# Rotary attention with gated context adapter and top-two expert layer

A Trainium2 kernel in raw Bass, and a series of changes to it. Each change is traced through the code, then its result is given.

The kernel handles 32 batches of 128 rows in a software pipeline written as one instruction stream per engine: `first` fills it, `step` works on several neighbouring batches at once, and `last` drains it. SP loads inputs, PE runs projections, transposes, scores and value products, Act evacuates PSUM and takes exponentials, and DVE and Pool do rotation, norms, maxima, residuals and routing. Operands are split into f16 high and low parts, and `project` adds three of the four cross terms in one PSUM bank. The banks `ma[0]`, `ma[1]`, `md[0]` and `md[1]` are reused by many stages of this pipeline, and inside it nothing but explicit semaphore counts, most of them expressed as `Event.at(batch, k)`, orders one engine against another. A second phase gathers rows by expert, runs the gated expert products and adds the weighted results to the output.

## The inputs

The reference program's inputs, by name, type and shape:

~~~text
x: float32 [32, 128, 512]
ctx_2048: float32 [32, 128, 512]
mask_Bx1xSxS_fk0: float32 [32, 1, 128, 128]
L0_xattn_Wq: float32 [512, 512]
L0_xattn_Wk: float32 [512, 512]
L0_xattn_Wv: float32 [512, 512]
L0_xattn_Wo: float32 [512, 512]
L0_xattn_gate: float32 [1, 32, 1, 1]
L0_ffn_router_w: float32 [8, 512]
L0_ffn_w1: float32 [8, 704, 512]
L0_ffn_w2: float32 [8, 512, 352]
~~~

## The kernel

This version passes the check below. Parts that the changes do not touch are left out, as marked.

~~~python
from contextlib import ExitStack
import numpy as np
import concourse.bass as bass
from concourse import mybir
F32, F32R, F16 = mybir.dt.float32, mybir.dt.float32r, mybir.dt.float16
BF16, I32, U32 = mybir.dt.bfloat16, mybir.dt.int32, mybir.dt.uint32
ALU, ACT, AX = mybir.AluOpType, mybir.ActivationFunctionType, mybir.AxisListType
P = 128
NB = 32
T = NB * P
D = 512
NC_ = D // P
NH = 32
HD = D // NH
NE = 8
F = 352
FCH = [(0, 128), (128, 128), (256, 96)]
WS = 64.0
YS = 16.0
EPS = 1e-5
PAIRS = NH // 2
GROUPS = NH // 4
VW = HD + 1
LB = 4
SLOTS = 2 * T // P + NE - 1
TAB = 16
TERMS = ((0, 0), (0, 1), (1, 0))
# ... lines 28 to 32 left out
    def shift(self, d):
        return Batch(self.it, self.off + d, self.unroll)
    def use(self, buffers):
        return self.unroll // buffers * self.it + self.off // buffers
class Event:
    def __init__(self, sem, per=1):
        self.sem, self.per = sem, per
    def at(self, batch, k=None):
        value = self.per * batch.n + (self.per if k is None else k)
        return max(value, 0) if isinstance(value, int) else value
class Loaded:
    def __init__(self, sems):
        self.sems = sems
    def sem(self, batch):
        return self.sems[batch.off % len(self.sems)]
    def at(self, batch):
        value = 16 * batch.use(len(self.sems)) + 16
        return max(value, 0) if isinstance(value, int) else value
def attention_phase(nc, ctx, dram, keep):
    def sb(name, shape, dt):
        return ctx.enter_context(nc.sbuf_tensor(name, shape, dt))
    def ps(name, shape, dt):
        return ctx.enter_context(nc.psum_tensor(name, shape, dt))
    def ev(name, per=1):
        return Event(keep["semaphores"].enter_context(nc.semaphore(name)), per)
    def ld(name, n):
        return Loaded([keep["semaphores"].enter_context(nc.semaphore(f"{name}{k}")) for k in range(n)])
# ... lines 60 to 75 left out
    cin = sb("cin", [P, D], F32)
    msk = sb("msk", [P, 2, P], F32)
    mskp = sb("mskp", [P, 2, 2, P], F32R)
    stat = sb("stat", [P, 2, 8], F32)
    mv = sb("mv", [P, 2, 4], F32)
    mhalf = sb("mhalf", [P, 1], F32)
    xcs = sb("xcs", [P, 2, D], F16)
    xT = sb("xT", [P, 2, NC_, P], F16)
    cT = sb("cT", [P, 2, NC_, P], F16)
    t1 = sb("t1", [P, D], F32)
    t2 = sb("t2", [P, D], F32)
    qs = sb("qs", [P, NH, 4, HD], F16)
    ks = sb("ks", [P, NH, 4, HD], F16)
# ... lines 89 to 125 left out
    ma = [ps(f"ma{k}", [P, 512], F32) for k in range(2)]
    md = [ps(f"md{k}", [P, 512], F32) for k in range(2)]
    sm = [bank[:, :].rearrange("p (a n) -> p a n", a=4) for bank in md]
    def half(bank):
        return bank[:, :].bitcast(F16).rearrange("p (a n) -> p a n", a=8)
    x_in, c_in, m_in, w_in = ld("x_in", 2), ld("c_in", 1), ld("m_in", 2), ld("w_in", 1)
    xr_in = ld("xr_in", 2)
    out_st, h2_st = ld("out_st", 1), ld("h2_st", 1)
    list_st, list_held = ev("list_st", 16 * NE), ev("list_held")
    const_in, wt_in = ld("const_in", 1), [ld(f"wt_in{k}", 1) for k in range(4)]
    pool_c, dve_c, act_c = ev("pool_c"), ev("dve_c"), ev("act_c")
    iot_d = ev("iot_d")
    wt_hi, wt_lo = ev("wt_hi"), ev("wt_lo")
    x_part = ev("x_part", 2)
    x_ve, x_rs, x_n = (ev(n) for n in ("x_ve", "x_rs", "x_n"))
    x_hi, x_lo, x_tp, x_T = ev("x_hi"), ev("x_lo"), ev("x_tp"), ev("x_T")
    c_hi, c_lo, c_tp, c_T = ev("c_hi"), ev("c_lo"), ev("c_tp"), ev("c_T")
    ak_p, av_p, q_p, k_p, v_p = (ev(n) for n in ("ak_p", "av_p", "q_p", "k_p", "v_p"))
    ak_hi, ak_lo, av_v, v_v = ev("ak_hi"), ev("ak_lo"), ev("av_v"), ev("v_v")
    q_t1, q_t2, q_r, q_hi, q_lo = (ev(n) for n in ("q_t1", "q_t2", "q_r", "q_hi", "q_lo"))
    k_t1, k_t2, k_r, k_hi, k_lo = (ev(n) for n in ("k_t1", "k_t2", "k_r", "k_hi", "k_lo"))
    m_hi, m_lo = ev("m_hi"), ev("m_lo")
    w_hi, w_lo = ev("w_hi"), ev("w_lo")
    stk_t, stk_o = ev("stk_t", GROUPS), ev("stk_o", GROUPS)
    s_pe, s_ad, s_own = ev("s_pe", GROUPS), ev("s_ad", GROUPS), ev("s_own", GROUPS)
    m_part, mp3, mp_t, m_T = ev("m_part", 4), ev("mp3"), ev("mp_t"), ev("m_T")
    t_pe, p_ex, av_pe, av_s = ev("t_pe", 2 * GROUPS), ev("p_ex", 2 * GROUPS), ev("av_pe", 2 * GROUPS), ev("av_s", 4)
    n_rc, n_rg, n_o1, n_o2, n_o = (ev(n) for n in ("n_rc", "n_rg", "n_o1", "n_o2", "n_o"))
    o_hi, o_lo, o_tp, o_T, o_p, x_2 = (ev(n) for n in ("o_hi", "o_lo", "o_tp", "o_T", "o_p", "x_2"))
# ... lines 155 to 179 left out
    def twice(t):
        return heads(t).unsqueeze(2).to_broadcast([P, NH, 2, HD])
    def slice_of(n, part):
        return w1s[:, bass.ds(n.n, 1), part, :].rearrange("p a n -> p (a n)")
    def m_bank():
        return md[0][:, :].bitcast(BF16)[:, 0:2 * P].rearrange(
            "p (a n) -> p a n", a=2)
    @block.sync
    def _(sp):
        def load_x(n):
            source = dram["x"](n)
            sp.wait_ge(x_n.sem, x_n.at(n.shift(-2)))
            sp.dma_start(xin[:, n.par, :], source).then_inc(x_in.sem(n), 16)
        def load_residual(n):
            source = dram["x"](n)
            sp.wait_ge(x_2.sem, x_2.at(n.shift(-2)))
            sp.dma_start(xres[:, n.par, :], source).then_inc(xr_in.sem(n), 16)
        def load_c(n):
            source = dram["ctx"](n)
            sp.wait_ge(c_lo.sem, c_lo.at(n.shift(-1)))
            sp.dma_start(cin[:, :], source).then_inc(c_in.sem(n), 16)
        def load_m(n):
            source = dram["mask"](n)
            sp.wait_ge(m_lo.sem, m_lo.at(n.shift(-2)))
            sp.wait_ge(s_own.sem, s_own.at(n.shift(-2)))
            sp.dma_start(msk[:, n.par, :], source).then_inc(m_in.sem(n), 16)
        def load_w(n):
            source = dram["w1"](n)
            sp.wait_ge(w_lo.sem, w_lo.at(n.shift(-1)))
            sp.dma_start(wst[:, :], source).then_inc(w_in.sem(n), 16)
        def store(n):
            out, h2 = dram["out"](n), dram["h2"](n)
            sp.wait_ge(x_2.sem, x_2.at(n))
            sp.dma_start(out, x2[:, :]).then_inc(out_st.sem(n), 16)
            sp.wait_ge(h_lo.sem, h_lo.at(n))
            sp.wait_ge(h_hi.sem, h_hi.at(n))
            sp.dma_start(h2, ohs[:, :, :].rearrange("p a n -> p (a n)")).then_inc(h2_st.sem(n), 16)
        for k, n in enumerate((0, 1, 2, 3)):
            stage = keep["stage"](n)
            sp.dma_start(stage, dram["w"][n]).then_inc(wt_in[n].sems[0], 16)
            if k == 0:
                load_c(A0)
                load_x(A0)
                load_m(A0)
                sp.dma_start(rope[:, :, :], dram["rope"]).then_inc(const_in.sems[0], 16)
                sp.dma_start(tg[:, :], dram["gate"].to_broadcast([P, NH])).then_inc(const_in.sems[0], 16)
                sp.dma_start(rwf[:, :, :], dram["router"]).then_inc(const_in.sems[0], 16)
        load_w(A0)
        load_x(A0.shift(1))
        def step(b, c, d, n, m):
            if m:
                load_x(m)
            if n:
                load_c(n)
                load_m(n)
            load_residual(b)
            if d:
                store(d)
            if n:
                load_w(n)
        def last(n):
            for used in (v_p, av_p):
                sp.wait_ge(used.sem, used.at(n))
            for e in range(len(keep["w2f"])):
                sp.dma_start(keep["w2f"][e][:, 0:2, :], dram["w2a"][e]).then_inc(keep["w2_in"][e], 16)
                sp.dma_start(keep["w2f"][e][0:96, 2, :], dram["w2b"][e]).then_inc(keep["w2_in"][e], 16)
            store(n)
        walk(sp, step, lambda b: None, last)
# ... lines 248 to 250 left out
    def _(pool):
        marks = [0]
        def const(ins):
            ins.then_inc(pool_c.sem, 1)
            marks[0] += 1
            pool.wait_ge(pool_c.sem, marks[0])
        const(pool.memset(mhalf[:, :], -0.5))
        const(pool.memset(held[:, 2:4], 1.0))
        const(pool.memset(identf[:, :], 1.0))
        const(pool.affine_select(out=identf[:, :], in_=identf[:, :], compare_op=ALU.is_equal, fill=0.0,
                                 base=0, pattern=[[-1, P]], channel_multiplier=1))
        const(pool.memset(vv[:, :, :, :, HD:VW], 1.0))
        const(pool.memset(qz[:, :, :, :], 0.0))
        const(pool.memset(ones[:, :], 1.0))
        const(pool.affine_select(out=tri[:, :], in_=ones[:, :], compare_op=ALU.is_gt, fill=0.0,
# ... lines 266 to 277 left out
        def stage_a(n):
            pool.wait_ge(x_ve.sem, x_ve.at(n))
            pool.tensor_tensor(mv[:, 0, 3:4], mv[:, 0, 2:3], mhalf[:, :], ALU.pow).then_inc(x_rs.sem, 1)
        def x_low(n):
            pool.wait_ge(x_hi.sem, x_hi.at(n))
            pool.tensor_tensor(xcs[:, 1, :], nat[:, :], xcs[:, 0, :], ALU.subtract).then_inc(x_lo.sem, 1)
        def rotate(n, e1, e2, er, eh, el, high, rest):
            pool.wait_ge(e1.sem, e1.at(n))
            pool.wait_ge(e2.sem, e2.at(n))
            pool.tensor_tensor(t1[:, :], t1[:, :], t2[:, :], ALU.add).then_inc(er.sem, 1)
            pool.wait_ge(eh.sem, eh.at(n))
            pool.wait_ge(er.sem, er.at(n))
            pool.tensor_tensor(rest, twice(t1), high, ALU.subtract).then_inc(el.sem, 1)
        def step(b, c, d, n, m):
            if d:
                own_out(d)
            w_slice(b)
            if n:
                rotate(n, q_t1, q_t2, q_r, q_hi, q_lo, qs[:, :, 0:2, :], qs[:, :, 2:4, :])
                rotate(n, k_t1, k_t2, k_r, k_hi, k_lo, ks[:, :, 0:4:2, :], ks[:, :, 1:4:2, :])
            if d:
                norm_h(d)
            if m:
                stage_a(m)
                x_low(m)
            if c:
                enter_lists(c)
        def w_slice(n):
            pool.wait_ge(w_hi.sem, w_hi.at(n))
            pool.tensor_tensor(slice_of(n, 1), wst[:, :], slice_of(n, 0),
                               ALU.subtract).then_inc(w_lo.sem, 1)
        def own_out(n):
            pool.wait_ge(n_rc.sem, n_rc.at(n))
            pool.tensor_tensor(avs[:, :, 0, 0:HD], avs[:, :, 0, 0:HD],
                               rc[:, :, 0:1].to_broadcast([P, NH, HD]), ALU.mult).then_inc(n_o1.sem, 1)
        def norm_h(n):
            pool.wait_ge(h_ve.sem, h_ve.at(n))
            pool.tensor_tensor(mv[:, 1, 3:4], mv[:, 1, 2:3], mhalf[:, :], ALU.pow).then_inc(h_rs.sem, 1)
        def enter_lists(n):
            pool.wait_ge(f_pos.sem, f_pos.at(n))
            pool.wait_ge(r_row.sem, r_row.at(n))
            pool.wait_ge(list_held.sem, list_held.at(n.shift(-1)))
            pool.tensor_tensor(held[:, 1:2], held[:, 2:3], held[:, 2:3], ALU.add).then_inc(list_held.sem, 1)
            for e in range(NE):
                pool.indirect_dma_start(
                    out=dram["lists"], out_offset=bass.IndirectOffsetOnAxis(ap=posi[:, e:e + 1], axis=0),
                    in_=row[:, e, :], in_offset=None).then_inc(list_st.sem, 16)
        def first(n):
            stage_a(n)
            rotate(n, q_t1, q_t2, q_r, q_hi, q_lo, qs[:, :, 0:2, :], qs[:, :, 2:4, :])
            rotate(n, k_t1, k_t2, k_r, k_hi, k_lo, ks[:, :, 0:4:2, :], ks[:, :, 1:4:2, :])
            stage_a(n.shift(1))
            x_low(n.shift(1))
        def last(n):
            pool.wait_ge(w_lo.sem, w_lo.at(n))
            pool.iota(iot, pattern=[[1, SLOTS]], base=0, channel_multiplier=0).then_inc(iot_d.sem, 1)
            own_out(n)
            norm_h(n)
            enter_lists(n.shift(-1))
            enter_lists(n)
# ... lines 338 to 340 left out
    def _(act):
        def x_high(n):
            act.wait_ge(x_n.sem, x_n.at(n))
            act.wait_ge(c_tp.sem, c_tp.at(n.shift(-1)))
            act.activation(xcs[:, 0, :], nat[:, :], ACT.Copy).then_inc(x_hi.sem, 1)
        def ctx_hi(n):
            act.wait_ge(c_in.sem(n), c_in.at(n))
            act.wait_ge(x_tp.sem, x_tp.at(n))
            act.activation(xcs[:, 0, :], cin[:, :], ACT.Copy).then_inc(c_hi.sem, 1)
        act.wait_ge(const_in.sem(A0), const_in.at(A0.shift(2)))
        act.activation(tg[:, :], tg[:, :], ACT.Tanh).then_inc(act_c.sem, 1)
        for k, n in enumerate((0, 1, 2, 3)):
            act.wait_ge(wt_in[n].sem(A0), wt_in[n].at(A0))
            act.activation(wts[n][:, :, 0, :], keep["stage"](n), ACT.Copy, scale=WS).then_inc(wt_hi.sem, 1)
            if k == 0:
                x_high(A0)
        act.wait_ge(const_in.sem(A0), const_in.at(A0.shift(2)))
        act.activation(rw[:, :, 0, :], rwf[:, :, :], ACT.Copy, scale=WS).then_inc(act_c.sem, 1)
        def x_turned(n):
            act.wait_ge(x_tp.sem, x_tp.at(n))
            act.wait_ge(v_p.sem, v_p.at(n.shift(-1)))
            act.activation(xT[:, :, :, :].rearrange("p a c n -> p (a c) n"), half(ma[0]),
                           ACT.Copy).then_inc(x_T.sem, 1)
        def ctx_turned(n):
            act.wait_ge(c_tp.sem, c_tp.at(n))
            act.wait_ge(av_p.sem, av_p.at(n.shift(-1)))
            act.activation(cT[:, :, :, :].rearrange("p a c n -> p (a c) n"), half(ma[0]),
                           ACT.Copy).then_inc(c_T.sem, 1)
        def ak_high(n):
            act.wait_ge(ak_p.sem, ak_p.at(n))
            act.wait_ge(stk_t.sem, stk_t.at(n.shift(-1)))
            act.activation(aks[:, :, 0:4:2, :], twice(ma[1]), ACT.Copy, scale=1 / WS).then_inc(ak_hi.sem, 1)
        def adapter_values(n):
            act.wait_ge(av_p.sem, av_p.at(n))
            act.wait_ge(av_pe.sem, av_pe.at(n.shift(-2)))
            act.activation(vv[:, n.par, 1, :, 0:HD], heads(ma[1]), ACT.Copy, scale=1 / WS).then_inc(av_v.sem, 1)
        def mask_hi(n):
            act.wait_ge(m_in.sem(n), m_in.at(n))
            act.wait_ge(t_pe.sem, t_pe.at(n.shift(-2)))
            act.activation(mskp[:, n.par, 0, :], msk[:, n.par, :], ACT.Copy).then_inc(m_hi.sem, 1)
        def q_high(n):
            act.wait_ge(q_r.sem, q_r.at(n))
            act.wait_ge(stk_t.sem, stk_t.at(n.shift(-1)))
            act.activation(qs[:, :, 0:2, :], twice(t1), ACT.Copy).then_inc(q_hi.sem, 1)
        def k_high(n):
            act.wait_ge(k_r.sem, k_r.at(n))
            act.wait_ge(stk_t.sem, stk_t.at(n.shift(-1)))
            act.activation(ks[:, :, 0:4:2, :], twice(t1), ACT.Copy).then_inc(k_hi.sem, 1)
        def own_values(n):
            act.wait_ge(v_p.sem, v_p.at(n))
            act.wait_ge(av_pe.sem, av_pe.at(n.shift(-2)))
            act.activation(vv[:, n.par, 0, :, 0:HD], heads(ma[0]), ACT.Copy, scale=1 / WS).then_inc(v_v.sem, 1)
        def stack_out(n, g):
            act.wait_ge(t_pe.sem, t_pe.at(n.shift(-1), 2 * g + 2))
            act.wait_ge(stk_t.sem, stk_t.at(n, g + 1))
            bank, pairs = half(ma[g % 2]), slice(2 * g, 2 * g + 2)
            for j in range(2):
                r = slice(64 * j, 64 * j + 64)
                act.activation(qz[r, pairs, j, :], bank[r, 0:2], ACT.Copy)
            keys = bank[:, 2:6].rearrange("p (k a) n -> p k a n", k=2)
            act.activation(kk[:, :, pairs, :], keys, ACT.Copy).then_inc(stk_o.sem, 1)
        def exps(n, u):
            path = u % 2
            act.wait_ge(t_pe.sem, t_pe.at(n, u + 1))
            act.wait_ge(av_pe.sem, av_pe.at(n, u - 1))
            act.activation(pr[:, path, :, :], st[path][:, :, :], ACT.Exp).then_inc(p_ex.sem, 1)
        def w_slice(n):
            act.wait_ge(w_in.sem(n), w_in.at(n))
            act.activation(slice_of(n, 0), wst[:, :], ACT.Copy, scale=WS)
            act.activation(wst[:, :], wst[:, :], ACT.Copy, scale=WS).then_inc(w_hi.sem, 1)
        def out_hi(n):
            act.wait_ge(n_o.sem, n_o.at(n))
            act.wait_ge(h_tp.sem, h_tp.at(n.shift(-1)))
            act.wait_ge(h2_st.sem(n.shift(-1)), h2_st.at(n.shift(-1)))
            act.activation(ohs[:, 0, :], nat[:, :], ACT.Copy).then_inc(o_hi.sem, 1)
        def out_T(n):
            act.wait_ge(o_tp.sem, o_tp.at(n))
            act.wait_ge(o_p.sem, o_p.at(n.shift(-1)))
            act.activation(oT[:, :, :, :].rearrange("p a c n -> p (a c) n"), half(md[0]),
                           ACT.Copy).then_inc(o_T.sem, 1)
        def h_high(n):
            act.wait_ge(h_n.sem, h_n.at(n))
            act.wait_ge(o_tp.sem, o_tp.at(n))
            act.activation(ohs[:, 0, :], nat[:, :], ACT.Copy).then_inc(h_hi.sem, 1)
        def h_transposed(n):
            act.wait_ge(h_tp.sem, h_tp.at(n))
            act.wait_ge(r_p.sem, r_p.at(n.shift(-1)))
            act.activation(hT[:, :, :, :].rearrange("p a c n -> p (a c) n"), half(md[0]), ACT.Copy).then_inc(h_T.sem, 1)
        def router_exp(n):
            act.wait_ge(r_gap.sem, r_gap.at(n))
            act.activation(gap[:, 1:2], gap[:, 0:1], ACT.Exp, scale=1 / WS).then_inc(r_ex.sem, 1)
        def step(b, c, d, n, m):
            for u in range(2 * GROUPS):
# ... lines 434 to 453 left out
                if u == 6 and n:
                    ak_high(n)
                if u == 7 and d:
                    h_transposed(d)
                if u == 11 and m:
                    x_high(m)
                if u >= 8 and n:
                    stack_out(n, u - 8)
            if n:
                own_values(n)
                adapter_values(n)
            if m:
                x_turned(m)
        def first(n):
            mask_hi(n)
            x_turned(n)
            ctx_hi(n)
            q_high(n)
            ctx_turned(n)
            k_high(n)
            ak_high(n)
            x_high(n.shift(1))
            for g in range(GROUPS):
                stack_out(n, g)
            own_values(n)
            adapter_values(n)
            x_turned(n.shift(1))
        def last(n):
            router_exp(n.shift(-1))
            out_hi(n)
            out_T(n)
            h_high(n)
            h_transposed(n)
            router_exp(n)
        walk(act, step, first, last)
    @block.vector
    def _(dve):
# ... lines 491 to 497 left out
        def x_low(n):
            dve.wait_ge(x_hi.sem, x_hi.at(n))
            dve.tensor_tensor(xcs[:, 1, :], nat[:, :], xcs[:, 0, :], ALU.subtract).then_inc(x_lo.sem, 1)
        def stats_x(n):
            dve.wait_ge(x_in.sem(n), x_in.at(n))
            dve.bn_stats(stat[:, 0, 0:6], xin[:, n.par, :]).then_inc(x_part.sem, 1)
            dve.wait_ge(x_part.sem, x_part.at(n, 1))
            dve.memset(held[:, 0:1], 0.0)
            dve.bn_aggr(mv[:, 0, 0:2], stat[:, 0, 0:6]).then_inc(x_part.sem, 1)
            dve.wait_ge(x_part.sem, x_part.at(n, 2))
            dve.tensor_scalar(mv[:, 0, 2:3], mv[:, 0, 1:2], EPS, None, ALU.add).then_inc(x_ve.sem, 1)
        def norm_x(n):
            dve.wait_ge(x_rs.sem, x_rs.at(n))
            dve.wait_ge(h_hi.sem, h_hi.at(n.shift(-3)))
            dve.wait_ge(h_lo.sem, h_lo.at(n.shift(-3)))
            dve.tensor_scalar(nat[:, :], xin[:, n.par, :], mv[:, 0, 0:1], mv[:, 0, 3:4], ALU.subtract,
                              ALU.mult).then_inc(x_n.sem, 1)
        pool_c_all = 19
        dve.wait_ge(pool_c.sem, pool_c_all)
        dve.tensor_copy(ident16[:, :], identf[:, :]).then_inc(dve_c.sem, 1)
        dve.tensor_copy(identr[:, :], identf[:, :]).then_inc(dve_c.sem, 1)
        dve.tensor_copy(ident_bf[:, :], identf[:, :]).then_inc(dve_c.sem, 1)
        for k, n in enumerate((0, 1, 2, 3)):
            if k == 0:
# ... lines 522 to 539 left out
        def rotate(n, tab, bank, proj, e1, e2, free):
            dve.wait_ge(proj.sem, proj.at(n))
            free()
            cos = rope[:, tab, :].unsqueeze(1).to_broadcast([P, NH, HD])
            dve.tensor_tensor(heads(t1), heads(bank), cos, ALU.mult).then_inc(e1.sem, 1)
            for j in range(2):
                a, z = slice(8 * j, 8 * j + 8), slice(8 - 8 * j, 16 - 8 * j)
                sin = rope[:, tab + 1, a].unsqueeze(1).to_broadcast([P, NH, HD // 2])
                i = dve.tensor_tensor(heads(t2)[:, :, a], heads(bank)[:, :, z], sin, ALU.mult)
            i.then_inc(e2.sem, 1)
# ... lines 550 to 559 left out
        def maxima(n, g):
            dve.wait_ge(s_pe.sem, s_pe.at(n, g + 1))
            dve.wait_ge(s_own.sem, s_own.at(n, g))
            dve.tensor_reduce(mx[:, 1, 4 * g:4 * g + 4], sm[1][:, :, :], AX.X, ALU.max).then_inc(s_ad.sem, 1)
            for j in range(4):
                h = 4 * g + j
# ... lines 566 to 568 left out
        def neg_max(n):
            dve.wait_ge(s_own.sem, s_own.at(n))
            dve.wait_ge(s_ad.sem, s_ad.at(n))
            dve.wait_ge(mp_t.sem, mp_t.at(n.shift(-1)))
            p3 = [mp[:, :, k, :] for k in range(3)]
            dve.tensor_scalar(p3[0], mx[:, :, :], -1.0, None, ALU.mult).then_inc(m_part.sem, 1)
            dve.wait_ge(m_part.sem, m_part.at(n, 1))
            dve.scalar_tensor_tensor(out=mr[:, :, :], in0=mx[:, :, :], scalar=-1.0, in1=p3[0],
# ... lines 577 to 590 left out
        def norm_out(n):
# ... lines 592 to 596 left out
            dve.tensor_tensor(avs[:, :, 1, 0:HD], avs[:, :, 1, 0:HD],
                              rc[:, :, 1:2].to_broadcast([P, NH, HD]), ALU.mult).then_inc(n_o2.sem, 1)
        def sum_out(n, x_batch):
            if x_batch:
# ... lines 601 to 606 left out
            dve.tensor_tensor(heads(nat), avs[:, :, 0, 0:HD], avs[:, :, 1, 0:HD], ALU.add).then_inc(n_o.sem, 1)
        def out_low(n):
            dve.wait_ge(o_hi.sem, o_hi.at(n))
            dve.tensor_tensor(ohs[:, 1, :], nat[:, :], ohs[:, 0, :], ALU.subtract).then_inc(o_lo.sem, 1)
        def residual(n):
            dve.wait_ge(o_p.sem, o_p.at(n))
            dve.wait_ge(xr_in.sem(n), xr_in.at(n))
            dve.wait_ge(out_st.sem(n.shift(-1)), out_st.at(n.shift(-1)))
            dve.scalar_tensor_tensor(out=x2[:, :], in0=md[1][:, :], scalar=1 / WS, in1=xres[:, n.par, :],
                                     op0=ALU.mult, op1=ALU.add).then_inc(x_2.sem, 1)
            dve.wait_ge(x_2.sem, x_2.at(n))
            dve.bn_stats(stat[:, 1, 0:6], x2[:, :]).then_inc(h_part.sem, 1)
            dve.wait_ge(h_part.sem, h_part.at(n, 1))
            dve.memset(held[:, 0:1], 0.0)
            dve.bn_aggr(mv[:, 1, 0:2], stat[:, 1, 0:6]).then_inc(h_part.sem, 1)
            dve.wait_ge(h_part.sem, h_part.at(n, 2))
            dve.tensor_scalar(mv[:, 1, 2:3], mv[:, 1, 1:2], EPS, None, ALU.add).then_inc(h_ve.sem, 1)
        def norm_h(n):
            dve.wait_ge(h_rs.sem, h_rs.at(n))
            dve.wait_ge(o_hi.sem, o_hi.at(n))
            dve.wait_ge(o_lo.sem, o_lo.at(n))
            dve.tensor_scalar(nat[:, :], x2[:, :], mv[:, 1, 0:1], mv[:, 1, 3:4], ALU.subtract,
                              ALU.mult).then_inc(h_n.sem, 1)
# ... lines 630 to 632 left out
        def router_logits(n):
            dve.wait_ge(r_p.sem, r_p.at(n))
            dve.tensor_copy(lg[:, :], md[1][:, 0:NE]).then_inc(r_lg.sem, 1)
        def router_top(n):
            dve.wait_ge(r_lg.sem, r_lg.at(n))
            dve.memset(held[:, 0:1], 0.0)
            dve.max(top[:, :], lg[:, :]).then_inc(r_pick.sem, 1)
# ... lines 640 to 658 left out
        def router_counts(n):
            dve.wait_ge(f_p.sem, f_p.at(n))
            dve.tensor_tensor(pos[:, :], md[1][:, 0:NE], count[:, :], ALU.add).then_inc(f_c.sem, 1)
            dve.wait_ge(f_c.sem, f_c.at(n))
            dve.tensor_tensor(count[:, :], md[1][:, NE:2 * NE], count[:, :], ALU.add).then_inc(f_cnt.sem, 1)
        def router_weights(n):
            dve.wait_ge(r_ex.sem, r_ex.at(n))
            dve.tensor_scalar(gap[:, 2:3], gap[:, 1:2], 1.0, None, ALU.add).then_inc(r_weigh.sem, 1)
            dve.wait_ge(r_weigh.sem, r_weigh.at(n, 1))
            dve.reciprocal(gap[:, 3:4], gap[:, 2:3]).then_inc(r_weigh.sem, 1)
            dve.wait_ge(r_weigh.sem, r_weigh.at(n, 2))
            dve.tensor_tensor(w2nd[:, :], gap[:, 1:2], gap[:, 3:4], ALU.mult).then_inc(r_weigh.sem, 1)
            dve.tensor_scalar(wsel[:, :], oh[:, 0, :], gap[:, 3:4], None, ALU.mult).then_inc(r_weigh.sem, 1)
            dve.wait_ge(r_weigh.sem, r_weigh.at(n, 3))
            dve.wait_ge(r_weigh.sem, r_weigh.at(n, 4))
# ... lines 674 to 733 left out
        def first(n):
            rotate_q(n)
            ctx_lo(n)
            rotate_k(n)
            ak_low(n)
            stats_x(n.shift(1))
            norm_x(n.shift(1))
            for g in range(GROUPS):
                maxima(n, g)
            neg_max(n)
        def last(n):
            norm_out(n)
            sum_out(n, None)
            router_top(n.shift(-1))
            out_low(n)
            router_counts(n.shift(-1))
            router_weights(n.shift(-1))
            residual(n)
            norm_h(n)
            h_low(n)
            router_logits(n)
            router_top(n)
            router_counts(n)
            router_weights(n)
            experts_slots()
# ... lines 759 to 792 left out
    def _(pe):
        def transposes(bank, src):
            for part in range(2):
                for c in range(NC_):
                    i = pe.transpose(half(bank)[:, part * NC_ + c, :], src[:, part, c * P:(c + 1) * P], ident16[:, :])
            return i
        def project(bank, xt, w, cols=D):
            for n in range(len(TERMS) * NC_):
                (a, z), c = TERMS[n // NC_], n % NC_
                i = pe.matmul(bank[:, 0:cols], xt[:, a, c, :], w[:, c, z, :], start=(n == 0), stop=(n == 11))
            return i
        def wait_weight(k):
            pe.wait_ge(wt_lo.sem, k)
        def x_turn(n):
            pe.wait_ge(x_hi.sem, x_hi.at(n))
            pe.wait_ge(x_lo.sem, x_lo.at(n))
            pe.wait_ge(v_v.sem, v_v.at(n.shift(-1)))
            transposes(ma[0], xcs).then_inc(x_tp.sem, 1)
        def q(n):
            pe.wait_ge(x_T.sem, x_T.at(n))
            project(ma[0], xT, wq).then_inc(q_p.sem, 1)
        def k(n):
            pe.wait_ge(av_v.sem, av_v.at(n.shift(-1)))
            project(ma[1], xT, wk).then_inc(k_p.sem, 1)
        def ctx_turn(n):
            pe.wait_ge(c_hi.sem, c_hi.at(n))
            pe.wait_ge(c_lo.sem, c_lo.at(n))
            pe.wait_ge(q_t1.sem, q_t1.at(n))
            pe.wait_ge(q_t2.sem, q_t2.at(n))
            transposes(ma[0], xcs).then_inc(c_tp.sem, 1)
        def ak(n):
            pe.wait_ge(c_T.sem, c_T.at(n))
            pe.wait_ge(k_t1.sem, k_t1.at(n))
            pe.wait_ge(k_t2.sem, k_t2.at(n))
            project(ma[1], cT, wk).then_inc(ak_p.sem, 1)
        def v(n):
            pe.wait_ge(stk_o.sem, stk_o.at(n, GROUPS - 1))
            project(ma[0], xT, wv).then_inc(v_p.sem, 1)
        def avp(n):
            pe.wait_ge(stk_o.sem, stk_o.at(n))
            project(ma[1], cT, wv).then_inc(av_p.sem, 1)
        def turn_pairs(src, bank, at, p0, count):
            for p in range(count):
                pair = src[:, 2 * (p0 + p):2 * (p0 + p) + 2, :, :].rearrange("q h a d -> q (h a d)")
                i = pe.transpose(half(bank)[:, at + p, :], pair, ident16[:, :])
            return i
        def stack(n, g):
            if g == 0:
                pe.wait_ge(q_lo.sem, q_lo.at(n))
                pe.wait_ge(k_lo.sem, k_lo.at(n))
                pe.wait_ge(ak_lo.sem, ak_lo.at(n))
            if g >= 2:
                pe.wait_ge(stk_o.sem, stk_o.at(n, g - 1))
            turn_pairs(qs, ma[g % 2], 0, 2 * g, 2)
            turn_pairs(ks, ma[g % 2], 2, 2 * g, 2)
            turn_pairs(aks, ma[g % 2], 4, 2 * g, 2).then_inc(stk_t.sem, 1)
        def scores(n, g):
            pe.wait_ge(stk_o.sem, stk_o.at(n, g + 1))
            if g == 0:
                pe.wait_ge(r_lg.sem, r_lg.at(n.shift(-2)))
            for path, keys, used in ((1, akst, s_ad), (0, kst, s_own)):
                pe.wait_ge(used.sem, used.at(n, g))
                for j in range(4):
                    h = 4 * g + j
                    i = pe.matmul(sm[path][:, j, :], qz[:, h // 2, h % 2, :], keys[:, h // 2, :],
                                  start=True, stop=True)
            i.then_inc(s_pe.sem, 1)
        def max_turn(n):
            pe.wait_ge(mp3.sem, mp3.at(n))
            for path in range(2):
                i = pe.transpose(m_bank()[0:3 * NH, path, :], mp[:, path, :, :].rearrange("p a h -> p (a h)"),
                                 ident_bf[:, :])
            i.then_inc(mp_t.sem, 1)
# ... lines 866 to 888 left out
        def values(n, u):
            g, path = u // 2, u % 2
            pe.wait_ge(p_ex.sem, p_ex.at(n, u + 1))
            if u == 0:
                pe.wait_ge(av_v.sem, av_v.at(n))
                pe.wait_ge(v_v.sem, v_v.at(n))
            if u % 4 == 0:
                pe.wait_ge(av_s.sem, av_s.at(n, u // 4 - 1))
            for j in range(4):
                h = 4 * g + j
                i = pe.matmul(av[g // 2 % 2][:, h % 8, path, :], pr[:, path, j, :], vv[:, n.par, path, h, :],
                              start=True, stop=True)
            i.then_inc(av_pe.sem, 1)
        def out_turn(n):
            pe.wait_ge(o_hi.sem, o_hi.at(n))
            pe.wait_ge(o_lo.sem, o_lo.at(n))
            transposes(md[0], ohs).then_inc(o_tp.sem, 1)
        def out_project(n):
            pe.wait_ge(o_T.sem, o_T.at(n))
            pe.wait_ge(f_cnt.sem, f_cnt.at(n.shift(-1)))
            pe.wait_ge(f_c.sem, f_c.at(n.shift(-1)))
            project(md[1], oT, wo).then_inc(o_p.sem, 1)
        def h_turn(n):
            pe.wait_ge(h_lo.sem, h_lo.at(n))
            pe.wait_ge(h_hi.sem, h_hi.at(n))
            transposes(md[0], ohs).then_inc(h_tp.sem, 1)
        def router(n):
            pe.wait_ge(h_T.sem, h_T.at(n))
            project(md[1], hT, rw, NE).then_inc(r_p.sem, 1)
        def places(n):
            pe.wait_ge(r_sel.sem, r_sel.at(n))
            pe.matmul(md[1][:, 0:NE], tri[:, :], sel[:, :], start=True, stop=True)
            pe.matmul(md[1][:, NE:2 * NE], ones[:, :], sel[:, :], start=True, stop=True).then_inc(f_p.sem, 1)
        def step(b, c, d, n, m):
            for u in range(2 * GROUPS):
                scores_T(b, u)
                if u == 1 and n:
                    q(n)
                if u == 2 and n:
                    k(n)
                    ctx_turn(n)
                if u == 2 and d:
                    out_turn(d)
                if u == 3 and c:
                    places(c)
                if u == 4 and d:
                    out_project(d)
                if u == 5 and n:
                    ak(n)
                if u == 7 and d:
                    h_turn(d)
                if u == 8 and d:
                    router(d)
                if u >= 8 and n:
                    stack(n, u - 8)
                if u >= 9 and n:
                    scores(n, u - 9)
                if u:
                    values(b, u - 1)
            values(b, 2 * GROUPS - 1)
            if n:
                scores(n, GROUPS - 1)
                v(n)
                avp(n)
            if m:
                x_turn(m)
            if n:
                max_turn(n)
        def first(n):
            pe.wait_ge(dve_c.sem, 1)
            x_turn(n)
            wait_weight(1)
            q(n)
            wait_weight(2)
            k(n)
            ctx_turn(n)
            ak(n)
            stack(n, 0)
            for g in range(GROUPS):
                if g + 1 < GROUPS:
                    stack(n, g + 1)
                scores(n, g)
            wait_weight(4)
            pe.wait_ge(dve_c.sem, 4)
            v(n)
            avp(n)
            x_turn(n.shift(1))
            max_turn(n)
        def last(n):
            places(n.shift(-1))
            out_turn(n)
            out_project(n)
            h_turn(n)
            router(n)
            places(n)
        walk(pe, step, first, last)
def expert_phase(nc, ctx, dram, keep):
    def sb(name, shape, dt):
        return ctx.enter_context(nc.sbuf_tensor(name, shape, dt))
    def ps(name, shape, dt):
        return ctx.enter_context(nc.psum_tensor(name, shape, dt))
    def sem(name):
        return keep["semaphores"].enter_context(nc.semaphore(name))
    def ev(name, per=1):
        return Event(sem(name), per)
# ... lines 994 to 996 left out
    KF = len(FCH)
# ... lines 998 to 1035 left out
    def _(sp):
        def load_w2(e):
            sp.dma_start(w2f[e % LB][:, 0:2, :], dram["w2a"][e]).then_inc(w2_in[e % LB], 16)
            sp.dma_start(w2f[e % LB][0:96, 2, :], dram["w2b"][e]).then_inc(w2_in[e % LB], 16)
        def load_last_w2():
            for e in range(LB, NE):
                sp.wait_ge(w2_hi.sem, w2_hi.at(Batch(0, 0), 2 * (e - LB) + 2))
                sp.wait_ge(w2_lo.sem, w2_lo.at(Batch(0, 0), 2 * (e - LB) + 2))
                load_w2(e)
        load_w2(LB - 1)
        sp.wait_ge(tab.sem, tab.at(Batch(0, 0), TAB))
        def step(s, is_first, is_last):
            place = number(sp, ati, s, NE * (T // P) - 1)
            source = dram["list_tiles"][bass.ds(place, 1), :, :].rearrange("a p n -> (a p) n")
            sp.wait_ge(w_row.sem, w_row.at(s.shift(-LB)))
            sp.wait_ge(g_in.sem(s), g_in.at(s.shift(-LB)))
            sp.dma_start(lrow[:, s.off % LB, :], source).then_inc(l_in.sem(s), 16)
            if isinstance(s.n, int) and s.n == 2:
                load_last_w2()
        walk(sp, step)
# ... lines 1056 to 1076 left out
        def step(s, is_first, is_last):
            gather(s)
            if s.off >= 3:
                add_rows(s.shift(-3))
            if is_last:
                for k in (-2, -1, 0):
                    add_rows(s.shift(k))
# ... lines 1084 to 1099 left out
        def step(s, is_first, is_last):
            act.wait_ge(gate_p.sem, gate_p.at(s))
            act.wait_ge(y_a.sem, y_a.at(s.shift(-1)))
            act.activation(sg[:, :], y1[s.par][0][:, 0:F], ACT.Silu, scale=1 / WS).then_inc(g_silu.sem, 1)
            if not is_last:
                rows_turned(s.shift(1))
            act.wait_ge(y_a.sem, y_a.at(s))
            act.wait_ge(y_tp.sem, y_tp.at(s.shift(-1)))
            act.activation(yp[:, 0, :], ya[:, :], ACT.Copy).then_inc(y_hi.sem, 1)
            if not is_first:
                expert_out(s.shift(-1))
            if is_last:
                expert_out(s)
# ... lines 1113 to 1127 left out
        def step(s, is_first, is_last):
            dve.wait_ge(l_in.sem(s), l_in.at(s))
            dve.wait_ge(y_st.sem(s), y_st.at(s.shift(-LB)))
            dve.tensor_copy(dst[:, s.off % LB:s.off % LB + 1], lrow[:, s.off % LB, 0:1].bitcast(I32))
            dve.wait_ge(y_o.sem, y_o.at(s.shift(-2)))
            dve.scalar_tensor_tensor(out=wrow[:, s.par:s.par + 1], in0=lrow[:, s.off % LB, 1:2],
                                     scalar=1 / (WS * YS), in1=valid[:, bass.ds(s.n, 1)],
                                     op0=ALU.mult, op1=ALU.mult).then_inc(w_row.sem, 1)
            dve.wait_ge(g_silu.sem, g_silu.at(s))
            dve.wait_ge(up_p.sem, up_p.at(s))
            dve.wait_ge(y_lo.sem, y_lo.at(s.shift(-1)))
            dve.wait_ge(y_hi.sem, y_hi.at(s.shift(-1)))
            dve.scalar_tensor_tensor(out=ya[:, :], in0=y1[s.par][1][:, 0:F], scalar=YS / WS, in1=sg[:, :],
                                     op0=ALU.mult, op1=ALU.mult).then_inc(y_a.sem, 1)
            dve.wait_ge(y_hi.sem, y_hi.at(s))
            dve.tensor_tensor(yp[:, 1, :], ya[:, :], yp[:, 0, :], ALU.subtract).then_inc(y_lo.sem, 1)
            dve.wait_ge(y_tp.sem, y_tp.at(s))
            dve.wait_ge(y_p.sem, y_p.at(s.shift(-1)))
            for part in range(2):
                dve.tensor_copy(yT[:, part, 0:2, :], py[:, KF * part:KF * part + 2, :])
                i = dve.tensor_copy(yT[0:96, part, 2, :], py[0:96, KF * part + 2, :])
            i.then_inc(y_T.sem, 1)
# ... lines 1150 to 1187 left out
        def step(s, is_first, is_last):
            d = s.shift(-1)
            if is_first:
                turn_rows(s)
            e = number(pe, exi, s, NE - 1)
            inner(s, 0, e)
            if not is_first:
                turn_inner(d)
            inner(s, 1, e)
            if not is_last:
                turn_rows(s.shift(1))
            if is_first:
                pe.wait_ge(w2_lo.sem, w2_lo.at(Batch(0, 0), 2 * NE))
                pe.wait_ge(w2_hi.sem, w2_hi.at(Batch(0, 0), 2 * NE))
            else:
                outer(d, number(pe, exi, d, NE - 1))
            if is_last:
                turn_inner(s)
                outer(s, number(pe, exi, s, NE - 1))
        walk(pe, step)
def program(nc, x, ctx, mask, wq, wk, wv, wo, gate, router, w1, w2a, w2b, rope, out):
    def tile(t):
        return lambda n: t[bass.ds(n.n, 1), :, :].rearrange("a p n -> (a p) n")
    h2 = nc.dram_tensor("h2_pairs", [T, 2 * D], F16, kind="Internal").ap()
    lists = nc.dram_tensor("lists", [NE * T, 2], F32, kind="Internal").ap()
    with ExitStack() as both:
        w1s = both.enter_context(nc.sbuf_tensor("w1s", [P, NE * NC_, 2, 2 * F], F16))
        count = both.enter_context(nc.sbuf_tensor("count", [P, NE], F32))
        ident16 = both.enter_context(nc.sbuf_tensor("ident16", [P, P], F16))
        qkv = [both.enter_context(nc.sbuf_tensor(f"w_{n}", [P, NC_, 2, D], F16)) for n in "qkv"]
        w2f = [t[:, :, :, :].rearrange("p c a n -> p (c a n)").bitcast(F32)[:, 0:len(FCH) * D].rearrange(
            "p (c n) -> p c n", n=D) for t in qkv]
        w2_in = [both.enter_context(nc.semaphore(f"w2_in{k}")) for k in range(4)]
        slots, k = [], 0
        wst = both.enter_context(nc.sbuf_tensor("wst", [P, 2 * F], F32))
# ... lines 1223 to 1228 left out
        tab = Event(both.enter_context(nc.semaphore("tab")))
        held = both.enter_context(nc.sbuf_tensor("held", [P, 4], F32))
# ... lines 1231 to 1251 left out
def kernel(x, ctx_2048, mask_Bx1xSxS_fk0, L0_xattn_Wq, L0_xattn_Wk, L0_xattn_Wv, L0_xattn_Wo, L0_xattn_gate,
# ... lines 1253 to 1268 left out
    args = [nc.dram_tensor(n, a.shape, mybir.dt.from_np(a.dtype), kind="ExternalInput").ap()
            for n, a in arrays.items()]
    out = nc.dram_tensor("out", (NB, P, D), F32, kind="ExternalOutput").ap()
# ... lines 1272 to 1275 left out
~~~

## The check

Each version is built for the chip and then run in the instruction-level simulator with its race detector on. The run must end, and the outputs must be finite and agree with the reference within bounds. A version can fail by a data race (a PSUM bank conflict among them), a semaphore race, a deadlock, NaN or inf, wrong values, a read of memory that it has not written, or a refusal by the build. The simulator fills memory that was never written with NaN and refuses most reads of bytes that still belong to an earlier tile.

## Change 1, to the kernel above

~~~diff
--- before.py
+++ after.py
@@ -457,11 +457,12 @@
                     h_transposed(d)
                 if u == 11 and m:
                     x_high(m)
+                if u == 11 and n:
+                    own_values(n)
+                if u == 14 and n:
+                    adapter_values(n)
                 if u >= 8 and n:
                     stack_out(n, u - 8)
-            if n:
-                own_values(n)
-                adapter_values(n)
             if m:
                 x_turned(m)
         def first(n):
@@ -474,9 +475,11 @@
             ak_high(n)
             x_high(n.shift(1))
             for g in range(GROUPS):
+                if g == 3:
+                    own_values(n)
+                if g == 6:
+                    adapter_values(n)
                 stack_out(n, g)
-            own_values(n)
-            adapter_values(n)
             x_turned(n.shift(1))
         def last(n):
             router_exp(n.shift(-1))
@@ -806,7 +809,7 @@
         def x_turn(n):
             pe.wait_ge(x_hi.sem, x_hi.at(n))
             pe.wait_ge(x_lo.sem, x_lo.at(n))
-            pe.wait_ge(v_v.sem, v_v.at(n.shift(-1)))
+            pe.wait_ge(stk_o.sem, stk_o.at(n.shift(-1), GROUPS - 1))
             transposes(ma[0], xcs).then_inc(x_tp.sem, 1)
         def q(n):
             pe.wait_ge(x_T.sem, x_T.at(n))
@@ -826,10 +829,10 @@
             pe.wait_ge(k_t2.sem, k_t2.at(n))
             project(ma[1], cT, wk).then_inc(ak_p.sem, 1)
         def v(n):
-            pe.wait_ge(stk_o.sem, stk_o.at(n, GROUPS - 1))
+            pe.wait_ge(stk_o.sem, stk_o.at(n, 3))
             project(ma[0], xT, wv).then_inc(v_p.sem, 1)
         def avp(n):
-            pe.wait_ge(stk_o.sem, stk_o.at(n))
+            pe.wait_ge(stk_o.sem, stk_o.at(n, 6))
             project(ma[1], cT, wv).then_inc(av_p.sem, 1)
         def turn_pairs(src, bank, at, p0, count):
             for p in range(count):
@@ -843,6 +846,10 @@
                 pe.wait_ge(ak_lo.sem, ak_lo.at(n))
             if g >= 2:
                 pe.wait_ge(stk_o.sem, stk_o.at(n, g - 1))
+            if g == 4:
+                pe.wait_ge(v_v.sem, v_v.at(n))
+            if g == 7:
+                pe.wait_ge(av_v.sem, av_v.at(n))
             turn_pairs(qs, ma[g % 2], 0, 2 * g, 2)
             turn_pairs(ks, ma[g % 2], 2, 2 * g, 2)
             turn_pairs(aks, ma[g % 2], 4, 2 * g, 2).then_inc(stk_t.sem, 1)
@@ -922,10 +929,7 @@
         def step(b, c, d, n, m):
             for u in range(2 * GROUPS):
                 scores_T(b, u)
-                if u == 1 and n:
-                    q(n)
                 if u == 2 and n:
-                    k(n)
                     ctx_turn(n)
                 if u == 2 and d:
                     out_turn(d)
@@ -939,6 +943,10 @@
                     h_turn(d)
                 if u == 8 and d:
                     router(d)
+                if u == 11 and n:
+                    v(n)
+                if u == 14 and n:
+                    avp(n)
                 if u >= 8 and n:
                     stack(n, u - 8)
                 if u >= 9 and n:
@@ -946,12 +954,13 @@
                 if u:
                     values(b, u - 1)
             values(b, 2 * GROUPS - 1)
+            if m:
+                x_turn(m)
             if n:
                 scores(n, GROUPS - 1)
-                v(n)
-                avp(n)
             if m:
-                x_turn(m)
+                q(m)
+                k(m)
             if n:
                 max_turn(n)
         def first(n):
@@ -965,14 +974,18 @@
             ak(n)
             stack(n, 0)
             for g in range(GROUPS):
+                if g == 2:
+                    wait_weight(4)
+                    v(n)
+                if g == 5:
+                    avp(n)
                 if g + 1 < GROUPS:
                     stack(n, g + 1)
                 scores(n, g)
-            wait_weight(4)
             pe.wait_ge(dve_c.sem, 4)
-            v(n)
-            avp(n)
             x_turn(n.shift(1))
+            q(n.shift(1))
+            k(n.shift(1))
             max_turn(n)
         def last(n):
             places(n.shift(-1))
~~~

The change moves `v`, `avp` and their evacuations in between the stacks, and issues `q` and `k` one step earlier, after `x_turn`. Two things are to be checked: whether `k` writes `ma[1]` only after `stack_out` for group 7 has read it, and whether the in-order waits of PE and Act on `stk_o`, `v_p`, `v_v`, `av_p` and `av_v` form no cycle.

In PE's `step`, `k(m)` comes after `scores(n, GROUPS - 1)`, which waits for `stk_o.at(n, g + 1)`, count 8. The `kk` activation of `stack_out` for group 7 posts that count, and it is the last of the three reads of `half(ma[1])` on Act's FIFO queue. `first` has the same order: `scores` with `g` = 7, then `k(n.shift(1))`. So `k` writes `ma[1]` only after group 7 has been read. The `avp` result was read before that, because `stack` for group 7 waits for `av_v`.

Act's order is `stack_out` 0 to 2, `own_values`, 3 to 5, `adapter_values`, 6, 7. PE's order is `stack` 0 to 2, `v`, 3 to 5, `avp`, 6, 7. `v` needs `stk_o` 3, posted before `own_values`; `own_values` needs `v_p`; `stack` 4 needs `v_v`. `avp` needs `stk_o` 6, from groups up to 5; `adapter_values` needs `av_p`; `stack` 7 needs `av_v`. Every wait points at work placed earlier in the other engine's order, so there is no cycle.

Verdict: it passes the check.

Result: the version passed the check.

## Change 2, on top of change 1

~~~diff
--- before.py
+++ after.py
@@ -815,7 +815,8 @@
             pe.wait_ge(x_T.sem, x_T.at(n))
             project(ma[0], xT, wq).then_inc(q_p.sem, 1)
         def k(n):
-            pe.wait_ge(av_v.sem, av_v.at(n.shift(-1)))
+            pe.wait_ge(x_T.sem, x_T.at(n))
+            pe.wait_ge(stk_o.sem, stk_o.at(n.shift(-1)))
             project(ma[1], xT, wk).then_inc(k_p.sem, 1)
         def ctx_turn(n):
             pe.wait_ge(c_hi.sem, c_hi.at(n))
~~~

The change makes `k` wait for its own batch's `x_T` and the previous batch's full `stk_o` count in place of the previous batch's `av_v`. Two things are to be checked: whether the full `stk_o` count implies that both `adapter_values` and the last `stack_out` have read `ma[1]`, and whether Act can reach that count and `x_T` without anything PE issues after `k`.

Act's order in both `step` and `first` puts `adapter_values(n)` ahead of `stack_out` for groups 6 and 7. `stk_o` rises once per group, on the `kk` activation, so the full count of 8 is posted by group 7, the last of Act's reads of `ma[1]` for that batch. The Trainium skill's TensorE page states that ScalarE's queue is strict FIFO. PE has in addition passed `av_v.at(n)` itself, in `stack` for `g == 7`. Both the adapter read and the group 7 read therefore precede the write by `k`.

`stack_out` for group 7 waits for `stk_t` 8 and for `t_pe` of the batch before. PE issues both producers in its loop, ahead of `x_turn`, `q` and `k`, and `scores(n, GROUPS - 1)` has already waited for `stk_o` 8. `x_turned(m)` waits for `x_tp` of `m` and `v_p` of the batch before, posted by `x_turn` and `v`, both issued before `k`; `q(m)` has already waited for `x_T`. For batch 0 the `stk_o` value is 8·(−1) + 8 = 0. Neither wait depends on later PE work.

Verdict: it passes the check.

Result: the version passed the check.

## Change 3, to the kernel above

~~~diff
--- before.py
+++ after.py
@@ -812,7 +812,8 @@
             pe.wait_ge(x_T.sem, x_T.at(n))
             project(ma[0], xT, wq).then_inc(q_p.sem, 1)
         def k(n):
-            pe.wait_ge(av_v.sem, av_v.at(n.shift(-1)))
+            pe.wait_ge(x_T.sem, x_T.at(n))
+            pe.wait_ge(stk_o.sem, stk_o.at(n.shift(-1)))
             project(ma[1], xT, wk).then_inc(k_p.sem, 1)
         def ctx_turn(n):
             pe.wait_ge(c_hi.sem, c_hi.at(n))
~~~

The change makes `k` wait for its own batch's `x_T` and the previous batch's full `stk_o` count in place of the previous batch's `av_v`. Two things are to be checked: whether the previous batch's `adapter_values` has read `ma[1]` before `k` writes it without the `av_v` wait, and whether both new waits are met by Act work that does not depend on `k`.

`avp` leaves its product for batch `b` in `ma[1]` at the end of one trip, and `adapter_values` reads it and posts `av_v`. In the next trip, where `n` is the batch after `b`, `k(n)` is issued at `u == 2`. At the end of `u` = 1 PE runs `values(b, u - 1)`, that is `values(b, 0)`, and its `if u == 0` branch waits for `av_v.at(b)`. This is exactly the count that `k` no longer asks for. PE's waits are taken in program order, so the adapter read of `ma[1]` is complete before `k` writes the bank. In `first` there is no earlier batch.

`q(n)` at `u == 1` has already waited for `x_T.at(n)`, so the first new wait holds on arrival. `avp(b)` waited for `stk_o.at(n)` of its own batch, all 8 counts, before writing `ma[1]` in the previous trip, so the second holds too. For batch 0 that value is 8·(−1) + 8 = 0. Neither wait can stop PE, and nothing that follows `k` is needed.

Verdict: it passes the check.

Result: the version passed the check.

## Change 4, to the kernel above

~~~diff
--- before.py
+++ after.py
@@ -806,7 +806,7 @@
         def x_turn(n):
             pe.wait_ge(x_hi.sem, x_hi.at(n))
             pe.wait_ge(x_lo.sem, x_lo.at(n))
-            pe.wait_ge(v_v.sem, v_v.at(n.shift(-1)))
+            pe.wait_ge(stk_o.sem, stk_o.at(n.shift(-1), GROUPS - 1))
             transposes(ma[0], xcs).then_inc(x_tp.sem, 1)
         def q(n):
             pe.wait_ge(x_T.sem, x_T.at(n))
~~~

The change makes `x_turn` wait for the previous batch's seventh `stk_o` count instead of its `v_v`. Two things are to be checked: whether `own_values` has read the previous batch's `v` result from `ma[0]` before `x_turn` overwrites it, and whether any wait PE passes between `v` and `x_turn`, such as the `stk_o` wait of `avp`, covers that read.

In `first`, PE issues `v(n)`, `avp(n)` and then `x_turn(n.shift(1))`. `v` leaves its product in `ma[0]`, and Act reads it in `own_values(n)`, which Act reaches only after all eight `stack_out` calls. `x_turn` then writes `ma[0]` with eight transposes. Its new wait asks for `stk_o` count 7, posted by `stack_out` for group 6, which lies ahead of `own_values` in Act's order.

The remaining waits do not reach further. `avp` waits for `stk_o` count 8, from `stack_out` for group 7, again ahead of `own_values`. `x_hi` of the next batch comes from `x_high(n.shift(1))`, which Act runs before its `stack_out` loop, and `x_lo` follows from it. In the other direction `own_values` waits for `v_p`, which orders it after `v` but after nothing that PE issues later. So the transposes and Act's read share one bank with no order between them. The Trainium skill's PSUM page says the hardware does not arbitrate such an access; the read of batch 0's own values can return corrupted data, which is a data race on `ma[0]`.

Verdict: it fails with a data race.

Result: the version failed with a data race.

~~~text
PsumBankConflict: PSUM bank conflict (core 0): Activation READ(ma0) and the earlier PE WRITE(ma0) both use PSUM bank 4, partitions 0-31, and nothing orders them: the earlier instruction is PE instruction #196 and engine Activation is only synchronized with PE instructions through #176. Two engines may not access one 2048-byte PSUM bank within the same 32-partition quadrant at the same time, reads included and whether or not their bytes overlap (here partitions 0-127 on PE and 0-127 on Activation): the bank is one single-ported RAM per partition and the hardware does not arbitrate. On trn2 the NEFF runs to completion and NRT reports TRAINIUM_NC_ERROR_TYPE_PSUM_COLLISION (NRT_EXEC_COMPLETED_WITH_ERR, code 1004), a colliding read can return corrupted data and a colliding Activation or DVE write is mostly dropped; measured for every pairing of a PE write, an Activation read or write and a DVE read or write in one block, clean across quadrants and across banks. Order the two with a semaphore wait, or put them on different banks. (neuron-cc's scheduler fences such pairs, in a pass concourse does not run; Tile serializes the accesses to each PSUM bank.)
[cut]
~~~

## Change 5, on top of change 2

~~~diff
--- before.py
+++ after.py
@@ -475,7 +475,7 @@
             ak_high(n)
             x_high(n.shift(1))
             for g in range(GROUPS):
-                if g == 3:
+                if g == 4:
                     own_values(n)
                 if g == 6:
                     adapter_values(n)
~~~

The change makes Act call `own_values` in `first` one group later, after `stack_out` for group 3 instead of before it. Two things are to be checked: whether `stack_out` for group 3 can finish without anything PE issues after the `v_v` wait in `stack` for group 4, and whether the `v` result in `ma[0]` stays intact until `own_values` reads it.

In `first`, Act now runs `stack_out` for groups 0 to 3, then `own_values`, then groups 4 and 5. `stack_out` for group 3 waits for `stk_t` count 4, posted by `stack(n, 3)`, and for `t_pe.at(n.shift(-1), 8)`, which for batch 0 is clipped to 0. PE issues `stack(n, 3)` in the trip with `g` = 2, right after `v`, while `stack(n, 4)` with its `v_v` wait comes in the trip with `g` = 3. Group 3 thus finishes on PE work already issued. `own_values` then needs `v_p`, posted before `stack(n, 3)`, and its `v_v` lets PE go on.

`v` writes `ma[0]` after `stk_o` count 3. `stack(n, 3)` uses `ma[g % 2]`, which is `ma[1]`, and `stack_out` for group 3 reads that same bank. `scores` for groups 2 and 3 write `sm`, the `md` banks. The next write to `ma[0]` is `stack(n, 4)`, and it waits for `v_v.at(n)`. The `v` product stays intact until `own_values` has read it.

Verdict: it passes the check.

Result: the version passed the check.

## Change 6, on top of change 2

~~~diff
--- before.py
+++ after.py
@@ -847,7 +847,7 @@
                 pe.wait_ge(ak_lo.sem, ak_lo.at(n))
             if g >= 2:
                 pe.wait_ge(stk_o.sem, stk_o.at(n, g - 1))
-            if g == 4:
+            if g == 5:
                 pe.wait_ge(v_v.sem, v_v.at(n))
             if g == 7:
                 pe.wait_ge(av_v.sem, av_v.at(n))
~~~

The change moves the `v_v` wait in `stack` from group 4 to group 5. Two things are to be checked: whether `own_values` has read `ma[0]` before the transposes of group 4 overwrite it, and whether the waits PE still passes ahead of those transposes, including `stk_o` at `g - 1`, reach past `own_values` in Act's order in both `step` and `first`.

`v(n)` leaves its product in `ma[0]` and posts `v_p`; `own_values(n)` on Act reads it and posts `v_v`. The next writer of `ma[0]` is `stack(n, 4)`, because `ma[g % 2]` with `g` = 4 is `ma[0]`. The `v_v` wait now runs only when `g` is 5, after the six transposes of group 4 have been issued. For those transposes the wait left in `stack` is `stk_o.at(n, 3)`.

In `first`, Act runs `stack_out` 0, 1 and 2, then `own_values` at `g == 3`, then `stack_out` 3. `stk_o` count 3 is therefore posted before `own_values`. After `v`, PE also passes `stack(n, 3)` with `stk_o` 2 and `scores(n, 2)` with `stk_o` 3, neither of which reaches past it. `step` has the same sequence, `v` at `u == 11` and `stack(n, 4)` at `u` = 12. The last PE work that `own_values` waits for is `v`, so PE's transposes and Act's read meet in one bank unordered. The own values of batch 0 can be read corrupted: a data race on `ma[0]` in `first`.

Verdict: it fails with a data race.

Result: the version failed with a data race.

~~~text
PsumBankConflict: PSUM bank conflict (core 0): Activation READ(ma0) and the earlier PE WRITE(ma0) both use PSUM bank 4, partitions 0-31, and nothing orders them: the earlier instruction is PE instruction #118 and engine Activation is only synchronized with PE instructions through #98. Two engines may not access one 2048-byte PSUM bank within the same 32-partition quadrant at the same time, reads included and whether or not their bytes overlap (here partitions 0-127 on PE and 0-127 on Activation): the bank is one single-ported RAM per partition and the hardware does not arbitrate. On trn2 the NEFF runs to completion and NRT reports TRAINIUM_NC_ERROR_TYPE_PSUM_COLLISION (NRT_EXEC_COMPLETED_WITH_ERR, code 1004), a colliding read can return corrupted data and a colliding Activation or DVE write is mostly dropped; measured for every pairing of a PE write, an Activation read or write and a DVE read or write in one block, clean across quadrants and across banks. Order the two with a semaphore wait, or put them on different banks. (neuron-cc's scheduler fences such pairs, in a pass concourse does not run; Tile serializes the accesses to each PSUM bank.)
[cut]
~~~
